# Expert matmuls moved from half-height to full-height contraction with a zero-padded weight tile

A Trainium2 kernel in raw Bass, reviewed for correctness before it was run.

## The reference

~~~python
import numpy as np
import jax
import jax.numpy as jnp
def _softmax(x, axis=-1):
    return jax.nn.softmax(x, axis=axis)
def _gelu(x):
    return jax.nn.gelu(x, approximate=True)
def _silu(x):
    return jax.nn.silu(x)
def _sigmoid(x):
    return jax.nn.sigmoid(x)
def _layernorm(x, axis=-1, eps=1e-05):
    m = jnp.mean(x, axis=axis, keepdims=True)
    v = jnp.var(x, axis=axis, keepdims=True)
    return (x - m) / jnp.sqrt(v + eps)
def _scatter_add(tgt, idx, src, axis=0):
    return tgt.at[idx].add(src)
def _segment_sum(src, seg, n):
    return jax.ops.segment_sum(src, seg, n)
kernel_name = 'mk_metaformer_d1_conv_nchw128_r2_fd9990'
def setup_inputs(seed: int=0):
    np.random.seed(seed)
    _w = jnp.asarray
    def _rec_inputs():
        import jax
        import jax.numpy as jnp
        _gk = jax.random.key(seed)
        x = -0.0001142 + 0.9999 * jax.random.normal(jax.random.fold_in(_gk, 1), (16, 64, 36, 100), jnp.float32)
        return x
    x = _rec_inputs()
    def _L0_conv_setup():
        import jax, jax.numpy as jnp
        import numpy as np
        B, C, H, W = (16, 64, 36, 100)
        K, PAD = (9, 4)
        def conv1d(x, w):
            return jax.lax.conv_general_dilated(x, w, window_strides=(1,), padding=[(PAD, PAD)], dimension_numbers=('NCH', 'OIH', 'NCH'))
        def sweep_fwd(seq, w):
            def step(carry, row):
                new = row + jax.nn.relu(conv1d(carry, w))
                return (new, new)
            _, out = jax.lax.scan(step, seq[0], seq[1:])
            return jnp.concatenate([seq[:1], out], axis=0)
        def sweep_bwd(seq, w):
            rev = seq[::-1]
            def step(carry, row):
                new = row + jax.nn.relu(conv1d(carry, w))
                return (new, new)
            _, out = jax.lax.scan(step, rev[0], rev[1:-1])
            return jnp.concatenate([seq[:1], out[::-1], seq[-1:]], axis=0)
        key = jax.random.key(seed)
        kx, kd, ku, kr, kl = jax.random.split(key, 5)
        s = 0.03
        return {'x': jax.random.normal(kx, (B, C, H, W), jnp.float32), 'w_d': jax.random.normal(kd, (C, C, 1, K), jnp.float32) * s, 'w_u': jax.random.normal(ku, (C, C, 1, K), jnp.float32) * s, 'w_r': jax.random.normal(kr, (C, C, K, 1), jnp.float32) * s, 'w_l': jax.random.normal(kl, (C, C, K, 1), jnp.float32) * s}
    _L0_conv_all = _L0_conv_setup()
    _L0_conv_in = {k: v for k, v in _L0_conv_all.items() if k in ('w_d', 'w_u', 'w_r', 'w_l')}
    del _L0_conv_all
    def _L0_ffn_setup():
        import jax, jax.numpy as jnp
        import numpy as np
        B, N, D, C, E, K = (8, 4096, 64, 64, 8, 2)
        key = jax.random.key(seed)
        k0, k1, k2 = jax.random.split(key, 3)
        x = jax.random.normal(k0, (B, N, D), dtype=jnp.float32)
        router_w = jax.random.normal(k1, (D, E), dtype=jnp.float32) * 0.05
        router_b = jnp.zeros((E,), dtype=jnp.float32)
        expert_w = jax.random.normal(k2, (E, D, C), dtype=jnp.float32) * (1.0 / np.sqrt(D))
        expert_b = jnp.zeros((E, C), dtype=jnp.float32)
        return {'x': x, 'router_w': router_w, 'router_b': router_b, 'expert_w': expert_w, 'expert_b': expert_b}
    _L0_ffn_all = _L0_ffn_setup()
    _L0_ffn_in = {k: v for k, v in _L0_ffn_all.items() if k in ('router_w', 'router_b', 'expert_w', 'expert_b')}
    del _L0_ffn_all
    return {'x': x, 'L0_conv_w_d': _L0_conv_in['w_d'], 'L0_conv_w_u': _L0_conv_in['w_u'], 'L0_conv_w_r': _L0_conv_in['w_r'], 'L0_conv_w_l': _L0_conv_in['w_l'], 'L0_ffn_router_w': _L0_ffn_in['router_w'], 'L0_ffn_router_b': _L0_ffn_in['router_b'], 'L0_ffn_expert_w': _L0_ffn_in['expert_w'], 'L0_ffn_expert_b': _L0_ffn_in['expert_b']}
def reference(x, L0_conv_w_d, L0_conv_w_u, L0_conv_w_r, L0_conv_w_l, L0_ffn_router_w, L0_ffn_router_b, L0_ffn_expert_w, L0_ffn_expert_b):
    import jax
    import jax.numpy as jnp
    def _L0_conv_ref(x, w_d, w_u, w_r, w_l):
        import jax, jax.numpy as jnp
        import numpy as np
        B, C, H, W = (16, 64, 36, 100)
        K, PAD = (9, 4)
        def conv1d(x, w):
            return jax.lax.conv_general_dilated(x, w, window_strides=(1,), padding=[(PAD, PAD)], dimension_numbers=('NCH', 'OIH', 'NCH'))
        def sweep_fwd(seq, w):
            def step(carry, row):
                new = row + jax.nn.relu(conv1d(carry, w))
                return (new, new)
            _, out = jax.lax.scan(step, seq[0], seq[1:])
            return jnp.concatenate([seq[:1], out], axis=0)
        def sweep_bwd(seq, w):
            rev = seq[::-1]
            def step(carry, row):
                new = row + jax.nn.relu(conv1d(carry, w))
                return (new, new)
            _, out = jax.lax.scan(step, rev[0], rev[1:-1])
            return jnp.concatenate([seq[:1], out[::-1], seq[-1:]], axis=0)
        wd = w_d[:, :, 0, :]
        wu = w_u[:, :, 0, :]
        wr = w_r[:, :, :, 0]
        wl = w_l[:, :, :, 0]
        rows = jnp.transpose(x, (2, 0, 1, 3))
        rows = sweep_fwd(rows, wd)
        rows = sweep_bwd(rows, wu)
        x = jnp.transpose(rows, (1, 2, 0, 3))
        cols = jnp.transpose(x, (3, 0, 1, 2))
        cols = sweep_fwd(cols, wr)
        cols = sweep_bwd(cols, wl)
        return jnp.transpose(cols, (1, 2, 3, 0))
    def _L0_ffn_ref(x, router_w, router_b, expert_w, expert_b):
        import jax, jax.numpy as jnp
        import numpy as np
        B, N, D, C, E, K = (8, 4096, 64, 64, 8, 2)
        router_probs = jax.nn.softmax(x @ router_w + router_b, axis=-1)
        top_p, top_i = jax.lax.top_k(router_probs, K)
        top_p = top_p / jnp.sum(top_p, axis=-1, keepdims=True)
        expert_out = jnp.einsum('bnd,edc->bnec', x, expert_w) + expert_b
        gathered = jnp.take_along_axis(expert_out, top_i[..., None], axis=2)
        return jnp.einsum('bnk,bnkc->bnc', top_p, gathered)
    def _gn(v, G=32, eps=1e-05):
        B_, C_, H_, W_ = v.shape
        g = v.reshape(B_, G, C_ // G, H_, W_)
        m = jnp.mean(g, axis=(2, 3, 4), keepdims=True)
        s = jnp.var(g, axis=(2, 3, 4), keepdims=True)
        return ((g - m) / jnp.sqrt(s + eps)).reshape(v.shape)
    def _ln_c(v, eps=1e-06):
        m = jnp.mean(v, axis=1, keepdims=True)
        s = jnp.var(v, axis=1, keepdims=True)
        return (v - m) / jnp.sqrt(s + eps)
    def _ln_t(v, eps=1e-05):
        m = jnp.mean(v, axis=-1, keepdims=True)
        s = jnp.var(v, axis=-1, keepdims=True)
        return (v - m) / jnp.sqrt(s + eps)
    def _to_tokens(v):
        B_, C_, H_, W_ = v.shape
        return v.reshape(B_, C_, H_ * W_).transpose(0, 2, 1)
    def _from_tokens(t, like):
        B_, C_, H_, W_ = like.shape
        return t.transpose(0, 2, 1).reshape(B_, C_, H_, W_)
    x = x + _L0_conv_ref(_ln_c(x), L0_conv_w_d, L0_conv_w_u, L0_conv_w_r, L0_conv_w_l)
    t = _to_tokens(x)
    t = t + _L0_ffn_ref(_ln_t(t), L0_ffn_router_w, L0_ffn_router_b, L0_ffn_expert_w, L0_ffn_expert_b)
    x = _from_tokens(t, x)
    return x
_drawn_inputs = setup_inputs
def setup_inputs(seed=0):
    import zlib
    import numpy as np
    out = dict(_drawn_inputs(seed))
    spreads = {'L0_ffn_router_b': (0.0, 0.1), 'L0_ffn_expert_b': (0.0, 0.368)}
    factors = {}
    for name, (base, spread) in spreads.items():
        noise = np.random.default_rng([zlib.crc32(name.encode()), seed]).standard_normal(out[name].shape)
        drawn = base * np.exp(spread * noise) if base else spread * noise
        out[name] = jnp.asarray(drawn.astype(out[name].dtype))
    for name, factor in factors.items():
        out[name] = (out[name] * factor).astype(out[name].dtype)
    return out
~~~

## The kernel before

This version passed the check below.

~~~python
from contextlib import ExitStack
import concourse.bass as bass
from concourse import mybir
F32 = mybir.dt.float32
F32R = mybir.dt.float32r
ALU = mybir.AluOpType
ACT = mybir.ActivationFunctionType
AX = mybir.AxisListType
def metaformer_kernel(nc, x, w_d, w_u, w_r, w_l, router_w, router_b, expert_w, expert_b, out):
    B, C, H, W = x.shape
    TAPS = w_d.shape[-1]
    E = expert_w.shape[0]
    P = 2 * C
    HP, WP = H // 2, W // 2
    SH = TAPS // 2 + 1
    SHIFTS = [0, -1, 1, -2, 2]
    TAPE = TAPS + 1
    G = 2
    BG = B // G
    REG = B * W
    NV, NH = BG * WP, HP * BG
    CH = 4
    BC = B // CH
    NC = REG // CH
    TN = 128
    TILES = -(-REG // TN)
    TAIL = REG - (TILES - 1) * TN
    NG = TILES * 2
    BIG = 1.0e30
    ctx = ExitStack()
    with ctx:
        def sb(name, shape, dt=F32):
            return ctx.enter_context(nc.sbuf_tensor(name, shape, dt))
        def sem(name):
            return ctx.enter_context(nc.semaphore(name))
        act_buf = sb("act_buf", [P, HP * REG])
        rows = act_buf[:, :].rearrange("p (h b w) -> p h b w", h=H, b=B)
        cols = act_buf[:, :].rearrange("p (j b w) -> p j b w", j=HP, b=B)
        x_in = sb("x_in", [P, 2, B, W])
        parts = sb("parts", [P, 2 * 2 * REG], F32R)
        nwv = SH * P
        vw = parts[:, 0:4 * nwv].rearrange("p (k l s m) -> p k l s m", k=2, l=2, s=SH)
        NPAD = BG * (WP + 2)
        carry = parts[:, 4 * nwv:4 * nwv + 2 * G * NPAD].rearrange("p (l g b w) -> p l g b w", l=2, g=G, b=BG)
        tok = parts[:, :].rearrange("p (s l n) -> p s l n", s=2, l=2)
        NSM = NG * E
        scratch = sb("scratch", [P, 2 * E * P + 9 * NSM])
        raw_w = scratch[:, 0:4 * C * TAPS].rearrange("p (k n) -> p k n", k=4)
        tape = act_buf[:, (HP * REG - 4 * C * TAPE):].rearrange("p (k t c) -> p k t c", k=4, t=TAPE)
        new_row = scratch[:, 0:2 * 2 * G * NV].rearrange("p (a q g n) -> p a q g n", a=2, q=2, g=G)
        gated = scratch[:, 0:2 * E * P].rearrange("p (a e m) -> p a e m", a=2, e=E)
        sm = scratch[:, 2 * E * P:].rearrange("p (k n e) -> p k n e", k=9, e=E)
        logit, hit, first, rest, second, gate1, gate2 = (sm[:, k] for k in range(7))
        gate = [sm[:, 7], sm[:, 8]]
        late = sb("late", [P, REG])
        hw = late[:, 0:2 * nwv].rearrange("p (k s m) -> p k s m", k=2, s=SH)
        logit_c = late[0:2 * E, :]
        kbuf = sb("kbuf", [P, G, HP, BG])
        sq = sb("sq", [P, 2, NC])
        lnv = sb("lnv", [P, 2, NC])
        rstd = sb("rstd", [P, 2, NC])
        xn = sb("xn", [P, 1, NC])
        ident = sb("ident", [P, P])
        mean_w = sb("mean_w", [P, P])
        center_w = sb("center_w", [P, P])
        eps_c = sb("eps_c", [P, 2])
        rank_w = sb("rank_w", [P, NG, E])
        ew = sb("ew", [P, E * C + E])
        eb = sb("eb", [P, E * C + E])
        em = sb("em", [P, 2, E * C], F32R)
        rm_f = sb("rm_f", [P, P])
        rm = sb("rm", [P, 2, P], F32R)
        best = sb("best", [P, 6, NG])
        banks = [ctx.enter_context(nc.psum_tensor(f"bank{i}", [P, 512], F32)) for i in range(8)]
        CONV = [0, 1]
        CEN, VAR = [2, 3], [4, 5]
        OUTS = [[0, 1], [2, 3]]
        TCEN, AUX = 4, 5
        SUM = [6, 7]
        s_wraw = sem("s_wraw")
        s_eraw = sem("s_eraw")
        s_x = [sem("s_x0"), sem("s_x1")]
        s_id0 = sem("s_id0")
        s_id = sem("s_id")
        s_cst = sem("s_cst")
        s_tape0 = sem("s_tape0")
        s_tape = sem("s_tape")
        s_wt = sem("s_wt")
        s_wh = sem("s_wh")
        s_wv = sem("s_wv")
        s_cmean = sem("s_cmean")
        s_em = sem("s_em")
        s_d = sem("s_d")
        s_sq = sem("s_sq")
        s_v = sem("s_v")
        s_ln = sem("s_ln")
        s_r = sem("s_r")
        s_xn = sem("s_xn")
        s_h = [sem(f"s_h{g}") for g in range(G)]
        s_l = [sem(f"s_l{g}") for g in range(G)]
        s_mm = [sem(f"s_mm{g}") for g in range(G)]
        s_new = [sem(f"s_new{g}") for g in range(G)]
        s_trv = sem("s_trv")
        s_tra = sem("s_tra")
        s_k = [sem(f"s_k{g}") for g in range(G)]
        s_hm = [sem(f"s_hm{g}") for g in range(G)]
        s_cb = [sem(f"s_cb{g}") for g in range(G)]
        s_t = sem("s_t")
        s_d2 = sem("s_d2")
        s_sq2 = sem("s_sq2")
        s_v2 = sem("s_v2")
        s_ln2 = sem("s_ln2")
        s_r2 = sem("s_r2")
        s_xn2 = sem("s_xn2")
        s_th = sem("s_th")
        s_tl = sem("s_tl")
        s_lg = sem("s_lg")
        s_lc = sem("s_lc")
        s_lt = sem("s_lt")
        s_sm = sem("s_sm")
        s_ex = sem("s_ex")
        s_p = sem("s_p")
        s_g = sem("s_g")
        s_ps = sem("s_ps")
        s_y = sem("s_y")
        s_o = sem("s_o")
        s_out = sem("s_out")
        block = ctx.enter_context(nc.Block())
        def pair_view(dram, j, q):
            return dram.rearrange("b c (j q) w -> q j c b w", q=2)[q, j]
        @block.sync
        def _(sp):
            def load(j, slot):
                for q in range(2):
                    sp.dma_start(x_in[q * C:(q + 1) * C, slot], pair_view(x, j, q)).then_inc(s_x[slot], 16)
            load(0, 0)
            load(1, 1)
            with sp.Fori(1, HP // 2) as i:
                for slot in range(2):
                    sp.wait_ge(s_d, 2 * CH * i - CH + CH * slot)
                    load(2 * i + slot, slot)
            for slot in range(2):
                sp.wait_ge(s_d, CH * (HP - 1 + slot))
                load(slot, slot)
            def store(j):
                sp.wait_ge(s_o, 2 + TILES * (j + 1))
                for q in range(2):
                    sp.dma_start(pair_view(out, j, q), cols[q * C:(q + 1) * C, j]).then_inc(s_out, 16)
            with sp.Fori(0, HP // 2 - 1) as i:
                for slot in range(2):
                    sp.wait_ge(s_t, CH * (2 * i + slot + 1))
                    load(2 * i + slot + 2, slot)
                    store(2 * i + slot)
            store(HP - 2)
            store(HP - 1)
            sp.wait_ge(s_out, HP * 32)
        @block.gpsimd
        def _(pool):
            nc.gpsimd.memset(ident[:, :], 0.0).then_inc(s_id0, 1)
            pool.wait_ge(s_id0, 1)
            nc.gpsimd.affine_select(out=ident[:, :], in_=ident[:, :], compare_op=ALU.not_equal, fill=1.0,
                                    base=0, pattern=[[-1, P]], channel_multiplier=1).then_inc(s_id, 1)
            def residual(j, slot, c):
                t = cols[:, j, c * BC:(c + 1) * BC]
                nc.gpsimd.tensor_tensor(t, t, x_in[:, slot, c * BC:(c + 1) * BC], ALU.add).then_inc(s_t, 1)
            def pair_sums(n, par):
                pool.wait_ge(s_g, 2 * n + 2 + 4)
                nc.gpsimd.tensor_tensor(gated[:, par, 0:4], gated[:, par, 0:4], gated[:, par, 4:8], ALU.add).then_inc(s_ps, 1)
                pool.wait_ge(s_ps, 2 * n + 1)
                nc.gpsimd.tensor_tensor(gated[:, par, 0:2], gated[:, par, 0:2], gated[:, par, 2:4], ALU.add).then_inc(s_ps, 1)
            def region(j, slot, tiles, tokens, nj, nslot, visit):
                for p in range(TILES):
                    if tokens and p in (0, 1, 3, 5):
                        if p == 0:
                            pool.wait_ge(s_x[nslot], 32 * (HP // 2 + visit))
                        residual(nj, nslot, (p + 1) // 2)
                    if tiles:
                        pair_sums(TILES * j + p, (TILES * slot + p) % 2)
            for g in range(G):
                pool.wait_ge(s_cb[g], 2 * W - 2)
            region(None, None, False, True, 0, 0, 1)
            region(0, 0, True, True, 1, 1, 1)
            with pool.Fori(1, HP // 2) as i:
                region(2 * i - 1, 1, True, True, 2 * i, 0, i + 1)
                region(2 * i, 0, True, True, 2 * i + 1, 1, i + 1)
            region(HP - 1, 1, True, False, None, None, None)
        SMN = 19
        NCST = 4 + E + 2 + 1
        @block.scalar
        def _(act):
            for k, w in enumerate((w_d, w_u, w_r, w_l)):
                flat = w.rearrange("o i a b -> o (i a b)")
                for q in range(2):
                    act.dma_start(raw_w[q * C:(q + 1) * C, k], flat).then_inc(s_wraw, 16)
            for q in range(2):
                half = slice(q * C, (q + 1) * C)
                act.dma_start(ew[half, 0:E * C].rearrange("p (e c) -> p e c", e=E),
                              expert_w.rearrange("e d c -> d e c")).then_inc(s_eraw, 16)
                act.dma_start(ew[half, E * C:], router_w).then_inc(s_eraw, 16)
            act.dma_start(eb[:, 0:E * C],
                          expert_b.rearrange("(o e) c -> o (e c)", o=1).broadcast_to([P, E * C])).then_inc(s_eraw, 16)
            act.dma_start(eb[:, E * C:], router_b.rearrange("(o e) -> o e", o=1).broadcast_to([P, E])).then_inc(s_eraw, 16)
            nc.scalar.preload_act_table_set("natural_log_exp_and_others")
            def square(n, b):
                act.wait_ge(s_d, n + 1)
                act.activation(sq[:, b], banks[CEN[b]][:, 0:NC], ACT.Square).then_inc(s_sq, 1)
            def inv_std(n, b):
                act.wait_ge(s_v, n + 1)
                act.wait_ge(s_xn, n + 1)
                act.activation(lnv[:, b], banks[VAR[b]][:, 0:NC], ACT.Ln, bias=eps_c[:, 0:1]).then_inc(s_ln, 1)
                act.wait_ge(s_ln, n + 1)
                act.activation(rstd[:, b], lnv[:, b], ACT.Exp, scale=-0.5).then_inc(s_r, 1)
            act.wait_ge(s_cst, NCST)
            for k in range(2 * CH + 1):
                if k < 2 * CH:
                    square(k, k % 2)
                if k >= 1:
                    inv_std(k - 1, (k - 1) % 2)
            for n in range(8):
                k = n // 2
                act.wait_ge(s_wt, n + 1)
                lo, hi = (0, 4) if n % 2 == 0 else (4, SH)
                dst = vw[:, k, 0, lo:hi] if k < 2 else hw[:, k - 2, lo:hi]
                act.activation(dst, banks[n][:, 0:(hi - lo) * P].rearrange("p (s m) -> p s m", m=P),
                               ACT.Copy).then_inc(s_wh, 1)
            act.wait_ge(s_xn, 2 + 2 * CH)
            for g in range(G):
                act.activation(carry[:, 0, g, :, 1:WP + 1],
                               rows[:, 0, g * BG:(g + 1) * BG], ACT.Copy).then_inc(s_h[g], 1)
            def down_round(t, g):
                act.wait_ge(s_new[g], t)
                act.activation(carry[:, 0, g, :, 1:WP + 1],
                               rows[:, t, g * BG:(g + 1) * BG], ACT.Copy).then_inc(s_h[g], 1)
            def down_pair(i, norm):
                for m in range(CH):
                    if norm:
                        square(CH * (i + 2) + m, m % 2)
                    down_round(2 * i + 1 + m // G, m % G)
                    if norm:
                        inv_std(CH * (i + 2) + m, m % 2)
            with act.Fori(0, (HP - 2) // 2) as i:
                for u in range(2):
                    down_pair(2 * i + u, True)
            down_pair(HP - 2, False)
            for g in range(G):
                down_round(H - 1, g)
            def round_row(t, par, q):
                for g in range(G):
                    act.wait_ge(s_new[g], t)
                    act.activation(carry[:, 0, g, :, 1:WP + 1],
                                   new_row[:, par, q, g].rearrange("p (b w) -> p b w", b=BG), ACT.Copy).then_inc(s_h[g], 1)
            def move_cross(j, par):
                for g in range(G):
                    for q in range(2):
                        dst = cols[q * C:(q + 1) * C, j, g * BG:(g + 1) * BG].rearrange("p b (w a) -> p b w a", a=2)[:, :, :, 1 - q]
                        src = new_row[(1 - q) * C:(2 - q) * C, par, q, g].rearrange("p (b w) -> p b w", b=BG)
                        act.activation(dst, src, ACT.Copy).then_inc(s_tra, 1)
            round_row(H, 1, 0)
            act.wait_ge(s_trv, G)
            move_cross(HP - 1, 1)
            with act.Fori(0, (HP - 2) // 2) as i:
                for par in range(2):
                    t = 4 * i + 2 * par + H + 1
                    round_row(t, par, 1)
                    round_row(t + 1, par, 0)
                    move_cross(HP - 2 - par - 2 * i, par)
            round_row(2 * H - 3, 0, 1)
            for g in range(G):
                act.wait_ge(s_new[g], 2 * H - 2)
            move_cross(0, 0)
            def copy_back(u, w):
                for g in range(G):
                    act.wait_ge(s_k[g], u + 1)
                    act.activation(cols[:, :, g * BG:(g + 1) * BG, w], kbuf[:, g], ACT.Copy).then_inc(s_cb[g], 1)
            with act.Fori(1, W) as u:
                copy_back(u, u)
            with act.Fori(W, 2 * W - 2) as u:
                w = u * -1 + (2 * W - 2)
                copy_back(u, w)
            def norm_square(j, c):
                act.wait_ge(s_d2, CH * j + c + 1)
                act.activation(sq[:, 0], banks[TCEN][:, 0:NC], ACT.Square).then_inc(s_sq2, 1)
            def norm_std(j, c):
                n = CH * j + c
                act.wait_ge(s_v2, n + 1)
                act.wait_ge(s_xn2, n)
                act.activation(lnv[:, 0], banks[AUX][:, 0:NC], ACT.Ln, bias=eps_c[:, 1:2]).then_inc(s_ln2, 1)
                act.wait_ge(s_ln2, n + 1)
                act.activation(rstd[:, 0], lnv[:, 0], ACT.Exp, scale=-0.5).then_inc(s_r2, 1)
            def round_tokens(j, slot, c):
                act.wait_ge(s_xn2, CH * j + c + 1)
                act.activation(tok[:, slot, 0, c * NC:(c + 1) * NC], xn[:, 0], ACT.Identity,
                               bias=1.0).then_inc(s_th, 1)
            def take_logits(j, c):
                act.wait_ge(s_lg, CH * j + c + 1)
                act.activation(logit_c[:, c * NC:(c + 1) * NC], banks[AUX][0:2 * E, 0:NC], ACT.Copy).then_inc(s_lc, 1)
            def exponential(j):
                act.wait_ge(s_sm, SMN * j + 12)
                act.activation(best[:, 3], best[:, 2], ACT.Exp).then_inc(s_ex, 1)
            def tokens(j, slot, reused):
                for c in range(CH):
                    if c == 0:
                        norm_square(j, 0)
                        norm_std(j, 0)
                        if reused:
                            act.wait_ge(s_p, 2 * TILES * (j - 1))
                    round_tokens(j, slot, c)
                    if c < CH - 1:
                        norm_square(j, c + 1)
                    take_logits(j, c)
                    if c < CH - 1:
                        norm_std(j, c + 1)
                exponential(j)
            tokens(0, 0, False)
            tokens(1, 1, False)
            with act.Fori(1, HP // 2) as i:
                for slot in range(2):
                    tokens(2 * i + slot, slot, True)
        @block.vector
        def _(dve):
            nc.vector.memset(best[:, :, :], 0.0).then_inc(s_xn, 2)
            nc.vector.memset(tape, 0.0).then_inc(s_tape0, 1)
            nc.vector.memset(parts[:, 4 * nwv:4 * nwv + 2 * G * NPAD].bitcast(F32), 0.0).then_inc(s_tape0, 1)
            nc.vector.memset(rm_f[:, :], 0.0).then_inc(s_g, 4)
            nc.vector.memset(lnv[:, 0, 0:1], 0.0).then_inc(s_o, 2)
            nc.vector.memset(lnv[:, 0, 1:2], 0.0).then_inc(s_tra, 1)
            for g in range(G):
                nc.vector.memset(lnv[:, 1, g:g + 1], 0.0).then_inc(s_cb[g], 1)
            for q in range(2):
                for a in range(2):
                    nc.vector.memset(mean_w[q * C:(q + 1) * C, a * C:(a + 1) * C],
                                     1.0 / C if a == q else 0.0).then_inc(s_cst, 1)
            for e in range(E):
                nc.vector.memset(rank_w[:, :, e], float(E - e)).then_inc(s_cst, 1)
            nc.vector.memset(eps_c[:, 0:1], 1.0e-6).then_inc(s_cst, 1)
            nc.vector.memset(eps_c[:, 1:2], 1.0e-5).then_inc(s_cst, 1)
            dve.wait_ge(s_id, 1)
            dve.wait_ge(s_cst, 4)
            nc.vector.tensor_tensor(center_w[:, :], ident[:, :], mean_w[:, :], ALU.subtract).then_inc(s_cst, 1)
            def normalise_rows(n, b, j, c):
                dve.wait_ge(s_r, n + 1)
                for q in range(2):
                    for a in range(2):
                        half = slice(q * C, (q + 1) * C)
                        src = banks[CEN[b]][half, 0:NC].rearrange("p (b w a) -> p b w a", b=BC, a=2)[:, :, :, a]
                        scl = rstd[half, b].rearrange("p (b w a) -> p b w a", b=BC, a=2)[:, :, :, a]
                        last = nc.vector.tensor_tensor(rows[a * C:(a + 1) * C, 2 * j + q, c * BC:(c + 1) * BC],
                                                       src, scl, ALU.mult)
                last.then_inc(s_xn, 1)
            for k in range(2 * CH):
                normalise_rows(k, k % 2, k // CH, k % CH)
            dve.wait_ge(s_wraw, 8 * 16)
            dve.wait_ge(s_tape0, 2)
            for k in range(4):
                for q in range(2):
                    nc.vector.tensor_copy(tape[q * C:(q + 1) * C, k, q:q + TAPS],
                                          raw_w[q * C:(q + 1) * C, k].rearrange("p (c t) -> p t c", t=TAPS)).then_inc(s_tape, 1)
            for n in range(4):
                lo, hi = (0, 4) if n % 2 == 0 else (4, SH)
                dve.wait_ge(s_wh, n + 1)
                nc.vector.tensor_tensor(vw[:, n // 2, 1, lo:hi], banks[n][:, 0:(hi - lo) * P].rearrange("p (s m) -> p s m", m=P),
                                        vw[:, n // 2, 0, lo:hi].bitcast(F32), ALU.subtract).then_inc(s_wv, 1)
            dve.wait_ge(s_cmean, 1)
            dve.wait_ge(s_eraw, 6 * 16)
            nc.vector.tensor_tensor(ew[:, 0:E * C], ew[:, 0:E * C], banks[0][:, 0:E * C], ALU.subtract).then_inc(s_em, 1)
            nc.vector.tensor_tensor(ew[:, E * C:], ew[:, E * C:], banks[1][:, 0:E], ALU.subtract).then_inc(s_em, 1)
            dve.wait_ge(s_em, 2)
            nc.vector.scalar_tensor_tensor(ew[:, :], eb[:, :], 1.0 / C, ew[:, :], ALU.mult, ALU.add).then_inc(s_em, 1)
            dve.wait_ge(s_em, 3)
            dve.wait_ge(s_g, 4)
            nc.vector.tensor_copy(em[:, 0], ew[:, 0:E * C]).then_inc(s_em, 1)
            for q in range(2):
                nc.vector.tensor_copy(rm_f[q * C:(q + 1) * C, q * E:(q + 1) * E], ew[q * C:(q + 1) * C, E * C:]).then_inc(s_em, 1)
            dve.wait_ge(s_em, 6)
            nc.vector.tensor_tensor(em[:, 1], ew[:, 0:E * C], em[:, 0].bitcast(F32), ALU.subtract).then_inc(s_em, 1)
            nc.vector.tensor_copy(rm[:, 0], rm_f[:, :]).then_inc(s_em, 1)
            dve.wait_ge(s_em, 8)
            nc.vector.tensor_tensor(rm[:, 1], rm_f[:, :], rm[:, 0].bitcast(F32), ALU.subtract).then_inc(s_em, 1)
            for g in range(G):
                dve.wait_ge(s_h[g], 1)
                nc.vector.tensor_tensor(carry[:, 1, g, :, 1:WP + 1], rows[:, 0, g * BG:(g + 1) * BG],
                                        carry[:, 0, g, :, 1:WP + 1].bitcast(F32),
                                        ALU.subtract).then_inc(s_l[g], 1)
            def down_step(t, g, between):
                row = rows[:, t, g * BG:(g + 1) * BG]
                conv = banks[CONV[g]][:, 0:NV].rearrange("p (b w) -> p b w", b=BG)
                dve.wait_ge(s_mm[g], t)
                nc.vector.scalar_tensor_tensor(row, conv, 0.0, row, ALU.max, ALU.add).then_inc(s_new[g], 1)
                between()
                dve.wait_ge(s_h[g], t + 1)
                nc.vector.tensor_tensor(carry[:, 1, g, :, 1:WP + 1], row,
                                        carry[:, 0, g, :, 1:WP + 1].bitcast(F32), ALU.subtract).then_inc(s_l[g], 1)
            def down_pair(i, before, norm):
                for m in range(CH):
                    def between():
                        if m == 0 and before:
                            normalise_rows(CH * (i + 1) + CH - 1, 1, i + 1, CH - 1)
                        if m > 0 and norm:
                            normalise_rows(CH * (i + 2) + m - 1, (m - 1) % 2, i + 2, m - 1)
                    down_step(2 * i + 1 + m // G, m % G, between)
            down_pair(0, False, True)
            down_pair(1, True, True)
            with dve.Fori(1, (HP - 2) // 2) as i:
                for u in range(2):
                    down_pair(2 * i + u, True, True)
            down_pair(HP - 2, True, False)
            for g in range(G):
                down_step(H - 1, g, lambda: None)
            def up_step(t, h, par, q):
                for g in range(G):
                    row = rows[:, h, g * BG:(g + 1) * BG].rearrange("p b w -> p (b w)")
                    dve.wait_ge(s_mm[g], t)
                    nc.vector.scalar_tensor_tensor(new_row[:, par, q, g], banks[CONV[g]][:, 0:NV], 0.0, row,
                                                   ALU.max, ALU.add).then_inc(s_new[g], 1)
                    dve.wait_ge(s_h[g], t + 1)
                    nc.vector.tensor_tensor(carry[:, 1, g, :, 1:WP + 1],
                                            new_row[:, par, q, g].rearrange("p (b w) -> p b w", b=BG),
                                            carry[:, 0, g, :, 1:WP + 1].bitcast(F32), ALU.subtract).then_inc(s_l[g], 1)
            def move_same(j, par):
                for g in range(G):
                    for q in range(2):
                        half = slice(q * C, (q + 1) * C)
                        dst = cols[half, j, g * BG:(g + 1) * BG].rearrange("p b (w a) -> p b w a", a=2)[:, :, :, q]
                        src = new_row[half, par, q, g].rearrange("p (b w) -> p b w", b=BG)
                        nc.vector.tensor_copy(dst, src).then_inc(s_trv, 1)
            PM = 2 * G
            for g in range(G):
                nc.vector.tensor_copy(new_row[:, 1, 1, g].rearrange("p (b w) -> p b w", b=BG),
                                      rows[:, H - 1, g * BG:(g + 1) * BG]).then_inc(s_trv, 1)
            up_step(H, H - 2, 1, 0)
            dve.wait_ge(s_trv, G)
            move_same(HP - 1, 1)
            with dve.Fori(0, (HP - 2) // 2) as i:
                h_odd = [i * -4 + (H - 3 - 2 * par) for par in range(2)]
                h_even = [i * -4 + (H - 4 - 2 * par) for par in range(2)]
                for par in range(2):
                    t = 4 * i + 2 * par + H + 1
                    if par == 1:
                        dve.wait_ge(s_tra, PM * (2 * i + 1) + 1)
                    else:
                        dve.wait_ge(s_tra, PM * 2 * i + 1)
                    up_step(t, h_odd[par], par, 1)
                    up_step(t + 1, h_even[par], par, 0)
                    move_same(HP - 2 - par - 2 * i, par)
            dve.wait_ge(s_tra, PM * (HP - 2) + 1)
            up_step(2 * H - 3, 1, 0, 1)
            for g in range(G):
                nc.vector.tensor_copy(new_row[:, 0, 0, g].rearrange("p (b w) -> p b w", b=BG),
                                      rows[:, 0, g * BG:(g + 1) * BG]).then_inc(s_new[g], 1)
            for g in range(G):
                dve.wait_ge(s_new[g], 2 * H - 2)
            move_same(0, 0)
            dve.wait_ge(s_tra, PM * HP + 1)
            dve.wait_ge(s_trv, G + PM * HP)
            for g in range(G):
                nc.vector.tensor_copy(kbuf[:, g], cols[:, :, g * BG:(g + 1) * BG, 0]).then_inc(s_k[g], 1)
            def col_step(u, w):
                for g in range(G):
                    dve.wait_ge(s_hm[g], u)
                    dve.wait_ge(s_cb[g], u)
                    nc.vector.scalar_tensor_tensor(kbuf[:, g], banks[CONV[g]][:, 0:NH].rearrange("p (j b) -> p j b", j=HP), 0.0,
                                                   cols[:, :, g * BG:(g + 1) * BG, w], ALU.max, ALU.add).then_inc(s_k[g], 1)
            with dve.Fori(1, W) as u:
                col_step(u, u)
            with dve.Fori(W, 2 * W - 2) as u:
                w = u * -1 + (2 * W - 2)
                col_step(u, w)
            def flat(j):
                return cols[:, j].rearrange("p b w -> p (b w)")
            def normalise(j, c):
                n = CH * j + c
                dve.wait_ge(s_r2, n + 1)
                if c > 0:
                    dve.wait_ge(s_tl, n)
                nc.vector.tensor_tensor(xn[:, 0], banks[TCEN][:, 0:NC], rstd[:, 0], ALU.mult).then_inc(s_xn2, 1)
            def second_part(j, slot, c):
                dve.wait_ge(s_th, CH * j + c + 1)
                nc.vector.scalar_tensor_tensor(tok[:, slot, 1, c * NC:(c + 1) * NC], xn[:, 0], 1.0,
                                               tok[:, slot, 0, c * NC:(c + 1) * NC].bitcast(F32),
                                               ALU.add, ALU.subtract).then_inc(s_tl, 1)
            def spread(v):
                return v.unsqueeze(2).to_broadcast([P, NG, E])
            m1, m2, gap, ex, den, idx = (best[:, k] for k in range(6))
            def softmax_steps(j, slot):
                v = nc.vector
                return [
                    lambda: v.tensor_copy(logit, banks[AUX][:, 0:NSM].rearrange("p (n e) -> p n e", e=E)),
                    lambda: v.tensor_reduce(m1, logit, AX.X, ALU.max),
                    lambda: v.tensor_tensor(hit, logit, spread(m1), ALU.is_equal),
                    lambda: v.tensor_tensor(hit, hit, rank_w[:, :, :], ALU.mult),
                    lambda: v.tensor_reduce(idx, hit, AX.X, ALU.max),
                    lambda: v.tensor_tensor(first, rank_w[:, :, :], spread(idx), ALU.is_equal),
                    lambda: v.scalar_tensor_tensor(rest, first, -BIG, logit, ALU.mult, ALU.add),
                    lambda: v.tensor_reduce(m2, rest, AX.X, ALU.max),
                    lambda: v.tensor_tensor(hit, rest, spread(m2), ALU.is_equal),
                    lambda: v.tensor_tensor(hit, hit, rank_w[:, :, :], ALU.mult),
                    lambda: v.tensor_reduce(idx, hit, AX.X, ALU.max),
                    lambda: v.tensor_tensor(gap, m2, m1, ALU.subtract),
                    lambda: v.tensor_tensor(second, rank_w[:, :, :], spread(idx), ALU.is_equal),
                    lambda: v.tensor_scalar(den, ex, 1.0, None, ALU.add),
                    lambda: v.reciprocal(m1, den),
                    lambda: v.tensor_tensor(gate1, first, spread(m1), ALU.mult),
                    lambda: v.scalar_tensor_tensor(gate2, second, 1.0, spread(ex), ALU.mult, ALU.mult),
                    lambda: v.tensor_tensor(gate2, gate2, spread(m1), ALU.mult),
                    lambda: v.tensor_tensor(gate[slot], gate1, gate2, ALU.add),
                ]
            def softmax(j, slot, lo, hi):
                steps = softmax_steps(j, slot)
                for k in range(lo, hi):
                    if k == 0:
                        dve.wait_ge(s_lt, j + 1)
                    elif k == 13:
                        dve.wait_ge(s_ex, j + 1)
                    if k > 0:
                        dve.wait_ge(s_sm, SMN * j + k)
                    steps[k]().then_inc(s_sm, 1)
            def gate_tile(j, slot, p, before):
                n, par = TILES * j + p, (TILES * slot + p) % 2
                if p == 0:
                    dve.wait_ge(s_sm, SMN * (j + 1))
                if p >= 2 or before:
                    dve.wait_ge(s_y, n - 1)
                for q in range(2):
                    dve.wait_ge(s_p, 2 * n + q + 1)
                    src = banks[OUTS[par][q]][:, 0:E * C].rearrange("p (e c) -> p e c", e=E)
                    scl = gate[slot][:, 2 * p + q].unsqueeze(2).to_broadcast([P, E, C])
                    nc.vector.tensor_tensor(gated[:, par, :, q * C:(q + 1) * C], src, scl, ALU.mult).then_inc(s_g, 1)
            def add_out(j, slot, p):
                n, par = TILES * j + p, (TILES * slot + p) % 2
                width, off = (TN, 0) if p < TILES - 1 else (TAIL, TN - TAIL)
                dst = flat(j)[:, p * TN:p * TN + width]
                dve.wait_ge(s_y, n + 1)
                nc.vector.tensor_tensor(dst, banks[SUM[par]][:, off:off + width], dst, ALU.add).then_inc(s_o, 1)
            def add_behind(j, slot, p, before):
                if p >= 2:
                    add_out(j, slot, p - 2)
                elif before:
                    add_out(j - 1, 1 - slot, TILES + p - 2)
            def region(j, slot, tiles, tokens, nj, nslot, before):
                for p in range(TILES):
                    if tokens and p in (2, 4, 6, 8):
                        normalise(nj, p // 2 - 1)
                    if tiles:
                        gate_tile(j, slot, p, before)
                        add_behind(j, slot, p, before)
                    if tokens:
                        if p in (2, 4, 6, 8):
                            second_part(nj, nslot, p // 2 - 1)
                        if p >= TILES - 3:
                            k = p - (TILES - 3)
                            softmax(nj, nslot, (0, 6, 13)[k], (6, 13, SMN)[k])
            region(None, None, False, True, 0, 0, False)
            region(0, 0, True, True, 1, 1, False)
            with dve.Fori(1, HP // 2) as i:
                region(2 * i - 1, 1, True, True, 2 * i, 0, True)
                region(2 * i, 0, True, True, 2 * i + 1, 1, True)
            region(HP - 1, 1, True, False, None, None, True)
            add_out(HP - 1, 1, TILES - 2)
            add_out(HP - 1, 1, TILES - 1)
        @block.tensor
        def _(pe):
            mm = nc.tensor.matmul
            def center(n, b, slot, c):
                pe.wait_ge(s_xn, n + 1)
                mm(banks[CEN[b]][:, 0:NC], center_w[:, :],
                   x_in[:, slot, c * BC:(c + 1) * BC].rearrange("p b w -> p (b w)"),
                   start=True, stop=True).then_inc(s_d, 1)
            def variance(n, b):
                pe.wait_ge(s_sq, n + 1)
                mm(banks[VAR[b]][:, 0:NC], mean_w[:, :], sq[:, b], start=True, stop=True).then_inc(s_v, 1)
            pe.wait_ge(s_id, 1)
            pe.wait_ge(s_cst, NCST)
            for k in range(2 * CH + 1):
                if k < 2 * CH:
                    if k % CH == 0:
                        pe.wait_ge(s_x[k // CH], 32)
                    center(k, k % 2, k // CH, k % CH)
                if k >= 1:
                    variance(k - 1, (k - 1) % 2)
            pe.wait_ge(s_xn, 2 + 2 * CH)
            pe.wait_ge(s_r, 2 * CH)
            for n in range(8):
                k = n // 2
                shifts = list(enumerate(SHIFTS))[0:4] if n % 2 == 0 else list(enumerate(SHIFTS))[4:SH]
                pe.wait_ge(s_tape, 2 * k + 2)
                for si, s in shifts:
                    t = 2 * s + TAPS // 2
                    taps = tape[:, k, t:t + 2].rearrange("p a c -> p (a c)")
                    last = nc.tensor.transpose(banks[n][:, (si % 4) * P:(si % 4 + 1) * P], taps, ident[:, :])
                last.then_inc(s_wt, 1)
            pe.wait_ge(s_eraw, 6 * 16)
            pe.wait_ge(s_wh, 4)
            pe.wait_ge(s_wv, 4)
            mm(banks[0][:, 0:E * C], mean_w[:, :], ew[:, 0:E * C], start=True, stop=True)
            mm(banks[1][:, 0:E], mean_w[:, :], ew[:, E * C:], start=True, stop=True).then_inc(s_cmean, 1)
            pe.wait_ge(s_em, 2)
            pe.wait_ge(s_wh, 8)
            def row_step(t, k, g, middle=lambda: None):
                acc = banks[CONV[g]][:, 0:NV].rearrange("p (b w) -> p b w", b=BG)
                def taps(wpart, cpart, first, final):
                    for si, s in enumerate(SHIFTS):
                        lo, hi = (max(0, -s), min(WP, WP - s)) if abs(s) != 1 else (0, WP)
                        last = mm(acc[:, :, lo:hi], vw[:, k, wpart, si], carry[:, cpart, g, :, lo + s + 1:hi + s + 1],
                                  start=first and si == 0, stop=final and si == SH - 1)
                    return last
                pe.wait_ge(s_h[g], t)
                taps(0, 0, True, False)
                middle()
                taps(1, 0, False, False)
                pe.wait_ge(s_l[g], t)
                taps(0, 1, False, True).then_inc(s_mm[g], 1)
            def down_pair(i, slot, visit):
                for m in range(CH):
                    n = CH * (i + 2) + m
                    def middle():
                        if m == 0:
                            pe.wait_ge(s_x[slot], 32 * visit)
                        center(n, m % 2, slot, m)
                    row_step(2 * i + 1 + m // G, 0, m % G, middle)
                    variance(n, m % 2)
            with pe.Fori(0, (HP - 2) // 2) as i:
                for u in range(2):
                    down_pair(2 * i + u, u, i + 2)
            for t in range(H - 3, H):
                for g in range(G):
                    row_step(t, 0, g)
            with pe.Fori(H, 2 * H - 2) as t:
                for g in range(G):
                    row_step(t, 1, g)
            def col_step(u, k):
                for g in range(G):
                    pe.wait_ge(s_k[g], u)
                    for si, s in enumerate(SHIFTS):
                        lo, hi = max(0, -s), min(HP, HP - s)
                        last = mm(banks[CONV[g]][:, lo * BG:hi * BG], hw[:, k, si],
                                  kbuf[:, g, lo + s:hi + s].rearrange("p j b -> p (j b)"),
                                  start=si == 0, stop=si == SH - 1)
                    last.then_inc(s_hm[g], 1)
            with pe.Fori(1, W) as u:
                col_step(u, 0)
            with pe.Fori(W, 2 * W - 2) as u:
                col_step(u, 1)
            def center_tokens(j, c):
                n = CH * j + c
                pe.wait_ge(s_t, n + 1)
                pe.wait_ge(s_xn2, n)
                mm(banks[TCEN][:, 0:NC], center_w[:, :],
                   cols[:, j, c * BC:(c + 1) * BC].rearrange("p b w -> p (b w)"),
                   start=True, stop=True).then_inc(s_d2, 1)
            def variance_tokens(j, c, first):
                n = CH * j + c
                pe.wait_ge(s_sq2, n + 1)
                if c > 0:
                    pe.wait_ge(s_lc, n)
                elif not first:
                    pe.wait_ge(s_sm, SMN * (j - 1) + 1)
                mm(banks[AUX][:, 0:NC], mean_w[:, :], sq[:, 0], start=True, stop=True).then_inc(s_v2, 1)
            def logits(j, slot, c):
                n = CH * j + c
                pe.wait_ge(s_tl, n + 1)
                span = slice(c * NC, (c + 1) * NC)
                mm(banks[AUX][:, 0:NC], rm[:, 0], tok[:, slot, 0, span], start=True, stop=False)
                mm(banks[AUX][:, 0:NC], rm[:, 1], tok[:, slot, 0, span], start=False, stop=False)
                mm(banks[AUX][:, 0:NC], rm[:, 0], tok[:, slot, 1, span], start=False, stop=True).then_inc(s_lg, 1)
            def tile_lo(p):
                return min(p * TN, REG - TN)
            def turn_logits(j):
                pe.wait_ge(s_lc, CH * (j + 1))
                for p in range(TILES):
                    last = mm(banks[AUX][:, 2 * E * p:2 * E * (p + 1)], logit_c[:, tile_lo(p):tile_lo(p) + TN],
                              ident[0:2 * E, 0:2 * E], start=True, stop=True)
                last.then_inc(s_lt, 1)
            def experts(j, slot, p):
                n, par = TILES * j + p, (TILES * slot + p) % 2
                span = slice(tile_lo(p), tile_lo(p) + TN)
                pe.wait_ge(s_g, 2 * n + 2)
                for a, b in ((0, 0), (0, 1), (1, 0)):
                    for q in range(2):
                        half = slice(q * C, (q + 1) * C)
                        last = mm(banks[OUTS[par][q]][:, 0:E * C], tok[half, slot, a, span], em[half, b],
                                  start=(a, b) == (0, 0), stop=(a, b) == (1, 0))
                        if (a, b) == (1, 0):
                            last.then_inc(s_p, 1)
            def sum_experts(n, par):
                pe.wait_ge(s_ps, 2 * n + 2)
                pe.wait_ge(s_o, n + 1)
                for e in range(2):
                    last = mm(banks[SUM[par]][:, 0:TN], gated[:, par, e], ident[:, :],
                              start=e == 0, stop=e == 1, is_transpose=True)
                last.then_inc(s_y, 1)
            def region(j, slot, tiles, tokens, nj, nslot, before, first):
                for p in range(TILES):
                    if tokens and p in (3, 5, 7, 9):
                        logits(nj, nslot, p // 2 - 1)
                    if tiles:
                        experts(j, slot, p)
                        if p >= 2 or before:
                            sum_experts(TILES * j + p - 2, (TILES * slot + p) % 2)
                    if tokens:
                        if p in (0, 2, 4, 6):
                            center_tokens(nj, p // 2)
                        if p in (1, 3, 5, 7):
                            variance_tokens(nj, p // 2, first)
                        if p == 10:
                            turn_logits(nj)
            pe.wait_ge(s_em, 9)
            region(None, None, False, True, 0, 0, False, True)
            region(0, 0, True, True, 1, 1, False, False)
            with pe.Fori(1, HP // 2) as i:
                region(2 * i - 1, 1, True, True, 2 * i, 0, True, False)
                region(2 * i, 0, True, True, 2 * i + 1, 1, True, False)
            region(HP - 1, 1, True, False, None, None, True, False)
            sum_experts(TILES * HP - 2, 0)
            sum_experts(TILES * HP - 1, 1)
_INS = ['x', 'L0_conv_w_d', 'L0_conv_w_u', 'L0_conv_w_r', 'L0_conv_w_l',
        'L0_ffn_router_w', 'L0_ffn_router_b', 'L0_ffn_expert_w', 'L0_ffn_expert_b']
def kernel(**inputs):
    import numpy as np
    import concourse.bacc as bacc
    from concourse.bass_utils import run_bass_kernel_spmd
    nc = bacc.Bacc("TRN2", target_bir_lowering=False, num_devices=1)
    arrays, args = {}, []
    for name in _INS:
        a = np.ascontiguousarray(inputs[name])
        arrays[name] = a
        args.append(nc.dram_tensor(name, a.shape, mybir.dt.from_np(a.dtype), kind="ExternalInput").ap())
    shape = arrays['x'].shape
    args.append(nc.dram_tensor("result", shape, F32, kind="ExternalOutput").ap())
    metaformer_kernel(nc, *args)
    r = run_bass_kernel_spmd(nc, [arrays], core_ids=[0])
    return r.results[0]["result"]
~~~

## The change

Each expert product contracted only the 64 partitions of one row parity, so two half-array matmuls alternated between two PSUM banks. This version keeps one copy of the expert weights per parity `q`, filled in that half's partitions and zero in the other, so a matmul contracts all 128 partitions of `tok` and the zero rows remove the other parity. Each bank's three-pass accumulation is now issued contiguously, so the vector engine can start gating parity 0 while the tensor engine computes parity 1. The preparation counts on `s_tape0` and `s_em` are raised to cover the extra memsets and split copies.

~~~diff
--- before.py
+++ after.py
@@ -66,9 +66,9 @@
         eps_c = sb("eps_c", [P, 2])
         rank_w = sb("rank_w", [P, NG, E])
         ew = sb("ew", [P, E * C + E])
         eb = sb("eb", [P, E * C + E])
-        em = sb("em", [P, 2, E * C], F32R)
+        em = sb("em", [P, 2, 2, E * C], F32R)
         rm_f = sb("rm_f", [P, P])
         rm = sb("rm", [P, 2, P], F32R)
         best = sb("best", [P, 6, NG])
         banks = [ctx.enter_context(nc.psum_tensor(f"bank{i}", [P, 512], F32)) for i in range(8)]
@@ -321,8 +321,10 @@
             nc.vector.memset(best[:, :, :], 0.0).then_inc(s_xn, 2)
             nc.vector.memset(tape, 0.0).then_inc(s_tape0, 1)
             nc.vector.memset(parts[:, 4 * nwv:4 * nwv + 2 * G * NPAD].bitcast(F32), 0.0).then_inc(s_tape0, 1)
             nc.vector.memset(rm_f[:, :], 0.0).then_inc(s_g, 4)
+            for q in range(2):
+                nc.vector.memset(em[(1 - q) * C:(2 - q) * C, q].bitcast(F32), 0.0).then_inc(s_tape0, 1)
             nc.vector.memset(lnv[:, 0, 0:1], 0.0).then_inc(s_o, 2)
             nc.vector.memset(lnv[:, 0, 1:2], 0.0).then_inc(s_tra, 1)
             for g in range(G):
                 nc.vector.memset(lnv[:, 1, g:g + 1], 0.0).then_inc(s_cb[g], 1)
@@ -349,9 +351,9 @@
                 last.then_inc(s_xn, 1)
             for k in range(2 * CH):
                 normalise_rows(k, k % 2, k // CH, k % CH)
             dve.wait_ge(s_wraw, 8 * 16)
-            dve.wait_ge(s_tape0, 2)
+            dve.wait_ge(s_tape0, 4)
             for k in range(4):
                 for q in range(2):
                     nc.vector.tensor_copy(tape[q * C:(q + 1) * C, k, q:q + TAPS],
                                           raw_w[q * C:(q + 1) * C, k].rearrange("p (c t) -> p t c", t=TAPS)).then_inc(s_tape, 1)
@@ -367,15 +369,19 @@
             dve.wait_ge(s_em, 2)
             nc.vector.scalar_tensor_tensor(ew[:, :], eb[:, :], 1.0 / C, ew[:, :], ALU.mult, ALU.add).then_inc(s_em, 1)
             dve.wait_ge(s_em, 3)
             dve.wait_ge(s_g, 4)
-            nc.vector.tensor_copy(em[:, 0], ew[:, 0:E * C]).then_inc(s_em, 1)
             for q in range(2):
+                half = slice(q * C, (q + 1) * C)
+                nc.vector.tensor_copy(em[half, q, 0], ew[half, 0:E * C]).then_inc(s_em, 1)
                 nc.vector.tensor_copy(rm_f[q * C:(q + 1) * C, q * E:(q + 1) * E], ew[q * C:(q + 1) * C, E * C:]).then_inc(s_em, 1)
-            dve.wait_ge(s_em, 6)
-            nc.vector.tensor_tensor(em[:, 1], ew[:, 0:E * C], em[:, 0].bitcast(F32), ALU.subtract).then_inc(s_em, 1)
+            dve.wait_ge(s_em, 7)
+            for q in range(2):
+                half = slice(q * C, (q + 1) * C)
+                nc.vector.tensor_tensor(em[half, q, 1], ew[half, 0:E * C], em[half, q, 0].bitcast(F32),
+                                        ALU.subtract).then_inc(s_em, 1)
             nc.vector.tensor_copy(rm[:, 0], rm_f[:, :]).then_inc(s_em, 1)
-            dve.wait_ge(s_em, 8)
+            dve.wait_ge(s_em, 10)
             nc.vector.tensor_tensor(rm[:, 1], rm_f[:, :], rm[:, 0].bitcast(F32), ALU.subtract).then_inc(s_em, 1)
             for g in range(G):
                 dve.wait_ge(s_h[g], 1)
                 nc.vector.tensor_tensor(carry[:, 1, g, :, 1:WP + 1], rows[:, 0, g * BG:(g + 1) * BG],
@@ -673,15 +679,13 @@
             def experts(j, slot, p):
                 n, par = TILES * j + p, (TILES * slot + p) % 2
                 span = slice(tile_lo(p), tile_lo(p) + TN)
                 pe.wait_ge(s_g, 2 * n + 2)
-                for a, b in ((0, 0), (0, 1), (1, 0)):
-                    for q in range(2):
-                        half = slice(q * C, (q + 1) * C)
-                        last = mm(banks[OUTS[par][q]][:, 0:E * C], tok[half, slot, a, span], em[half, b],
+                for q in range(2):
+                    for a, b in ((0, 0), (0, 1), (1, 0)):
+                        last = mm(banks[OUTS[par][q]][:, 0:E * C], tok[:, slot, a, span], em[:, q, b],
                                   start=(a, b) == (0, 0), stop=(a, b) == (1, 0))
-                        if (a, b) == (1, 0):
-                            last.then_inc(s_p, 1)
+                    last.then_inc(s_p, 1)
             def sum_experts(n, par):
                 pe.wait_ge(s_ps, 2 * n + 2)
                 pe.wait_ge(s_o, n + 1)
                 for e in range(2):
@@ -702,9 +706,9 @@
                         if p in (1, 3, 5, 7):
                             variance_tokens(nj, p // 2, first)
                         if p == 10:
                             turn_logits(nj)
-            pe.wait_ge(s_em, 9)
+            pe.wait_ge(s_em, 11)
             region(None, None, False, True, 0, 0, False, True)
             region(0, 0, True, True, 1, 1, False, False)
             with pe.Fori(1, HP // 2) as i:
                 region(2 * i - 1, 1, True, True, 2 * i, 0, True, False)
~~~

## The check

The check is the build for the chip, then a run in the instruction-level simulator with its race detector on. The run must end, and the outputs must be finite and agree with the reference within bounds. The ways it can end:

A. it passes
B. a data race: two accesses to the same memory (SBUF, PSUM or DRAM) that nothing orders, a PSUM bank conflict among them
C. a semaphore race: a wait that different increments can meet, or an increment or clear that is not ordered with a wait and can change what the wait sees
D. deadlock or hang: instructions wait on each other for ever, whether the build finds the cycle, the simulator stops, or the run times out
E. NaN or inf turns up in an output or on the way
F. wrong values: finite, but they differ from the reference by more than the check allows
G. a read of memory that was never written or still holds another tile's data, or an access out of bounds
H. the build refuses the kernel: no space, an operand or instruction that the hardware rules do not allow, or a check of the builder such as low-precision accumulation
I. the chip stops the program with an error

## The review, before the run

**Coverage of `em`.** The tile is now `[P, 2, 2, E * C]`, indexed (q, part, column). The memset `em[(1 - q) * C:(2 - q) * C, q]` zeroes partitions 64–127 for q=0 and 0–63 for q=1, over both parts. The copies and subtractions write `em[half, q, 0]` and `em[half, q, 1]` on the complementary half, all 512 columns. Every byte that `em[:, q, b]` reads is therefore written, and no two writers overlap. The tile is not aliased.

**Order of the memsets before the PE reads.** The memsets increment `s_tape0`. Its total is tape 1 + parts 1 + em 2 = 4, and the vector engine waits `dve.wait_ge(s_tape0, 4)` before any later `s_em` increment. The tensor engine's `pe.wait_ge(s_em, 11)` thus inherits that order. Nothing else waits on `s_tape0`.

**Counts on `s_em`.**
- The two mean subtractions give 2 and the bias fold gives 3.
- The q loop adds an `em` copy and an `rm_f` copy twice, giving 7. The wait for 7 protects the reads of `em[half, q, 0]` and `rm_f`.
- Two low-part subtractions give 9 and `rm[:, 0]` gives 10. The wait for 10 protects the read of `rm[:, 0]`.
- `rm[:, 1]` gives 11, which is the PE's wait.
- All increments come from one engine in order. The earlier PE wait for 2 is unchanged.
- The `rm_f` memset is still covered by `dve.wait_ge(s_g, 4)`.

**Counts on `s_p`.** Each tile still adds two increments: q=0 gives 2n+1 and q=1 gives 2n+2. `gate_tile` waits for `2 * n + q + 1` and reads `banks[OUTS[par][q]]`. The first increment now comes after q=0's third matmul and before any q=1 matmul. The vector engine can therefore read bank 0 (or 2) while PE writes bank 1 (or 3). Those are different banks, so there is no collision.

**PSUM reuse.** `pe.wait_ge(s_g, 2 * n + 2)`, with the initial 4 on `s_g`, means the gates of tiles 0..n-2 are finished. Tile n-2 was the last user of the same pair of banks. Reordering within the tile does not weaken this. Each bank has one `start` at (0,0) and one `stop` at (1,0), and the two groups never share a bank.

**Reuse of `tok`.** The scalar engine waits `s_p >= 2 * TILES * (j - 1)`. For j=2 that is 26, the q=1 increment of tile 12, issued after every matmul that reads slot 0. Both halves of `tok` are now read by both q groups, but the 26th increment still follows them all.

**Layout and numerics.** Partition q*64+c of `tok` is channel c of row parity q, and `em[:, q]` is nonzero only there. The sum is the former 64-row product plus exact zeros. `tok` is written on all 128 partitions and is finite, so zero times it is zero. The bias trick (tokens plus 1, weights plus b/C) still sums over one half only.

**Operand rules.** F32R matmuls with 128 rows already run for `rm`, and a 512-column moving operand was already used here. Zeroing an F32R tile through `.bitcast(F32)` matches the earlier memset of `parts`, whose pad columns also feed F32R matmuls. The vector subtractions take `ew[half]` and `em[half, q, 0]`, which start on the same partition.

**SBUF space.** Per partition: `act_buf` 115200, `x_in` 12800, `parts` 25600, `scratch` 15680, `late` 6400, `kbuf` 1152. `sq`, `lnv` and `rstd` take 9600 together, `xn` 1600, and the three 128-wide constants 1536. `eps_c` and `rank_w` take 840, `ew` and `eb` 4160, `em` 8192, `rm_f` and `rm` 1536, `best` 624. The total is about 204,920 bytes, 4096 more than before. The Trainium skill's SBUF page gives about 208 KiB (212,992 bytes) usable on trn2, so roughly 8 KB remains.

**Least trusted place.** The SBUF total and the F32-written zeros under an F32R read deserve the least trust. The first fits by the arithmetic, and the second has a precedent in the version that passed.

Chances: A 0.94, B 0.015, C 0.005, D 0.005, E 0.005, F 0.01, G 0.005, H 0.01, I 0.005.

Forecast: A

## The result

The version passed the check.

## Which parts matter

Each of these was run through the same check:

- the change without its part at lines 325 to 325 (from `nc.vector.memset(lnv[:, 0, 0:1], 0.0).then_inc(s_o, 2)`) of the kernel before: deadlocked ("DeadlockException: Deadlock detected! / simulate(): machine quiescent with 62 timeline(s) still parked — deadlock: /   core 0 I-1455: parked on SemWait { wait: SyncWait { sync_type: semaphore, id: 107, ant_name: Some("s_tape0"), wait_mode: sem_ge_imm, wait_value: Some(4), wait_reg: None }, receive_overhead_ns: 7 }")
- the change without its part at lines 353 to 353 (from `dve.wait_ge(s_tape0, 2)`) of the kernel before: passed the check
- the change without its part at lines 371 to 377 (from `nc.vector.tensor_copy(em[:, 0], ew[:, 0:E * C]).then_inc(s_em, 1)`) of the kernel before: was refused by the build ("AssertionError: tensor_copy free size mismatch: AP[0] has 1024 elements per partition, AP[1] has 512 elements per partition /   line 729, in kernel: metaformer_kernel(nc, *args) /   line 319, in metaformer_kernel: @block.vector")

## Why

The change holds because each weight tile is fully defined and each count was moved together with its increments.

**Coverage of `em`.** The new matmul reads `em[:, q, b]` on all 128 partitions. The memset `em[(1 - q) * C:(2 - q) * C, q]` fills one half of each parity's tile for both parts. The copy to `em[half, q, 0]` and the subtraction into `em[half, q, 1]` fill the other half. `tok` holds both row parities, so the zero rows remove the other parity and the sum equals the earlier 64-row product. The zeros only do this against finite values, and `round_tokens` and `second_part` write `tok` on all partitions. Before the first tile of a region reads a slot, PE has passed `pe.wait_ge(s_tl, n + 1)` for that slot's last chunk.

**The memsets and their count.** `dve.wait_ge(s_tape0, 4)` needs all four increments: `tape`, the `parts` slice and the two `em` memsets. All four stand before the wait, in the same vector program. With the `em` memsets left out, only two increments remain and the run deadlocked, with a timeline parked on `s_tape0` at value 4. The missing increments are the holder here; no other engine raises that semaphore. That run shows the coupling of count and memset. It stopped before it could show what unwritten rows would do to the output.

**The check does not need the raised wait.** With the wait left at 2, the kernel passed. The vector copies and subtractions touch the halves that the memsets do not, so nothing on the vector engine needs that wait for `em`. The first reader of the zeros is PE, much later. The vector program puts the `em` memsets ahead of the `s_cst` increments, the `s_em` increments and all of the `s_l` increments. PE waits on those three through `pe.wait_ge(s_cst, NCST)`, `pe.wait_ge(s_em, 11)` and `pe.wait_ge(s_l[g], t)`. Which of these chains the detector accepted is not shown.

**The `s_em` chain.** The increments run 2, 3, then four copies to 7, two subtractions to 9, `rm[:, 0]` to 10 and `rm[:, 1]` to 11. A natural slip was to keep `dve.wait_ge(s_em, 8)`. Count 8 is now met by the q=0 subtraction, so the read of `rm[:, 0]` would have had no wait behind its write. The Trainium skill's VectorE page says such a same-engine read can see stale data (not run).

**The shape.** With the old preparation block put back, `nc.vector.tensor_copy(em[:, 0], ew[:, 0:E * C])` was refused: 1024 elements per partition against 512. The new dimension therefore could not be half adopted unnoticed at this line.

**PSUM and `s_p`.** Each tile still gives two increments, q=0 at `2 * n + 1` and q=1 at `2 * n + 2`, which match the wait `2 * n + q + 1` in `gate_tile`. The first now arrives while PE works on q=1, in another bank of `OUTS[par]`. Reuse of the pair is guarded by `pe.wait_ge(s_g, 2 * n + 2)`: with the initial 4, tile n-2 has been gated. One increment per tile in place of two would have left the vector engine waiting (not run).

The reordered matmul loop was not run separately, so its share in the pass rests on reading. Whether the change makes the kernel faster is not shown.

## On a chip

Vector reads of the q=0 expert bank can now overlap all three PE matmuls into its partner, where before they could overlap only the last one; the Trainium skill's PSUM page supports this, since it reports accesses to different banks as clean on trn2. Nothing shown measures on a chip how F32R matmuls treat zeros written through an F32 view, or whether the full-height form saves time.

## The review in hindsight

The review was right, and the deciding steps were the coverage of `em` by complementary halves and the recount of `s_em` to 11 and `s_p` to two per tile. Its SBUF sum also agrees with the declared shapes, and the build accepted them.

One step was right but named a guard that the pass did not need. It rested the order of the memsets before the PE reads on `dve.wait_ge(s_tape0, 4)` and said PE "thus inherits that order". The run with that wait at 2 passed, so the wait was not what the pass depended on. The code gave a hint: the memsets and the vector writes to `em` touch disjoint partitions, and the only reader of the zeros is PE, behind many later vector increments such as those on `s_cst` and `s_l`. The review listed no second chain. This did not affect its verdict.

It was also right that nothing else waits on `s_tape0`, which is why the memsets' increments matter only to that one wait.

## What to carry to other kernels

When a half-height operand is widened with zeros, check that memsets and data writes together cover everything the wider read touches, and that the other operand is finite there. When increments are added to a shared semaphore, recount every wait on it: a raised wait whose value the remaining increments never reach deadlocks, as the run here showed. A raised wait may also be one that the check does not need, as the run at 2 showed, so look for the other chains that order the reader before calling one wait the guard.
